# A change to a kernel

A Trainium2 kernel in raw Bass. Each change is traced through the code before it is run; then its result is given, and at the end why.

## The inputs

The reference program's inputs, by name, type and shape:

~~~text
x: float32 [4, 1024, 256]
ctx_1024: float32 [4, 77, 256]
g_xattn: float32 [2]
g_ffn: float32 [2]
L0_xattn_Wq: float32 [256, 256]
L0_xattn_Wk: float32 [256, 256]
L0_xattn_Wv: float32 [256, 256]
L0_xattn_Wo: float32 [256, 256]
L0_xattn_bo: float32 [256]
L0_ffn_w1: float32 [1024, 256]
L0_ffn_b1: float32 [1024]
L0_ffn_w2: float32 [256, 1024]
L0_ffn_b2: float32 [256]
L1_xattn_Wq: float32 [256, 256]
L1_xattn_bq: float32 [256]
L1_xattn_Wk: float32 [256, 256]
L1_xattn_bk: float32 [256]
L1_xattn_Wv: float32 [256, 256]
L1_xattn_bv: float32 [256]
L1_xattn_Wo: float32 [256, 256]
L1_xattn_bo: float32 [256]
L1_ffn_Wr: float32 [8, 256]
L1_ffn_W1: float32 [8, 1024, 256]
L1_ffn_b1: float32 [8, 1024]
L1_ffn_W2: float32 [8, 256, 1024]
L1_ffn_b2: float32 [8, 256]
~~~

## The kernel

This version passes the check below. Parts that the changes do not touch are left out, as marked.

~~~python
import numpy as np
import concourse.bass as bass
from concourse import mybir
from contextlib import ExitStack
F32, F16, BF16 = mybir.dt.float32, mybir.dt.float16, mybir.dt.bfloat16
I32, U16 = mybir.dt.int32, mybir.dt.uint16
ACT, ALU, AX = mybir.ActivationFunctionType, mybir.AluOpType, mybir.AxisListType
P = 128
B, S, D = 4, 1024, 256
NT = B * S // P
TB = S // P
GT = 4
GN = GT * P
NG = NT // GT
KC = D // P
H, HD, NK = 16, 16, 77
# ... lines 17 to 19 left out
ROWS = [min(P, FK - P * c) for c in range(NC5)]
HEAD0 = [min(P * c // NK, HG - 3) for c in range(NC5)]
VW = HD + 1
M = 1024
MC = M // P
E, TOPK = 8, 2
ST = 256
NST = (B * S * TOPK + E * (ST - 1)) // ST
NSP = NST + 3
NSC = NSP * ST // P
ROWW = 2 * D + 2 * E
WS = 32.0
MAGIC = 1.5 * 2.0 ** 23
HALF, MAGIC_H = 1536.0, MAGIC + 0x6600
LN_EPS, RMS_EPS, Q_EPS = 1e-5, 1e-6, 1e-5
NPB = 4
LATE = 4
CODE0 = 0x0400
NPC = 4
PC = TOPK * NT // NPC
FAR = 65536.0
C_MASKK, C_MASKV, C_ONE = 0, HG, HG + 6 * NC5
C_CODE, C_IOTA, C_END = HG + 12 * NC5, HG + 12 * NC5 + NT, HG + 12 * NC5 + NT + P
H_IDF, H_IDB, H_UP, H_ONES, H_END = 0, P, 2 * P, 3 * P, 4 * P
# ... lines 44 to 52 stand in the diff
    es = ExitStack()
    with es:
# ... lines 55 to 57 left out
        def sem(name):
            if name not in sems:
                sems[name] = es.enter_context(nc.semaphore(name))
            return sems[name]
        def after(engine, name, value):
            if not isinstance(value, int) or value > 0:
                engine.wait_ge(sem(name), value)
# ... lines 65 to 68 left out
        X = sb("X", [P, NT, D], F32)
        WE = sb("WE", [P, E, 8 * M], F16)
# ... lines 71 to 76 left out
        mhalf = sb("mhalf", [P, 8], F32)
        warm = sb("warm", [P, 1], F32)
        bcol = sb("bcol", [P, 4], F32)[:, :]
        AREA = 10900
        late = WE[:, E - LATE:E, :].rearrange("p e n -> p (e n)").bitcast(F32)
        area = sb("area", [P, AREA], F32)
# ... lines 83 to 99 left out
        ps = es.enter_context(nc.psum_tensor("ps", [P, 8, 512], F32))
        idf = k16[:, H_IDF:H_IDF + P].bitcast(F16)
# ... lines 102 to 115 left out
        V = ar.take([B, KC * NC5, 6 * VW], F16)
# ... lines 117 to 141 left out
        cxt = pr.take([KC, B * NK])
        KT = pr.take([2, KC, B * NK], F16)
# ... lines 144 to 149 stand in the diff
        fw.l, fw.a = LATE * 4 * M, 4 * M
        fraw = fw.take([2, KC * M])
        w1q = fw.take([KC, M], F16)
# ... lines 153 to 173 left out
        assert fx.a <= 8 * M and fr.a == 0 and fr.l <= pr0
        fsq = fr.take([M], BF16)
        ra = Arena()
# ... lines 177 to 192 stand in the diff
        desc = ra.take([E])
        top, top_s = ra.take([TOPK, NT]), ra.take([NT])
        wts = ra.take([3, NT])
        pos, phi = ra.take([TOPK * NT]), ra.take([TOPK * NT])
# ... lines 197 to 207 stand in the diff
        xall = X[:].rearrange("p t d -> p (t d)")
        hid = xall[:, 0:4096].bitcast(F16).rearrange("p (a w n) -> p a w n", a=2, w=2)
        gel = xall[:, 4096:6144].rearrange("p (q n) -> p q n", q=4)
        b2t = xall[:, 6144:8192].rearrange("p (e n) -> p e n", e=E)
        ohL = [xall[:, b * 1024:(b + 1) * 1024].bitcast(F16).rearrange("p (n i) -> p n i", i=PC) for b in range(2)]
        ohH = [xall[:, 2048 + b * 1024:2048 + b * 1024 + PC * NSC // 2].bitcast(F16).rearrange("p (n i) -> p n i", i=PC) for b in range(2)]
# ... lines 214 to 219 stand in the diff
        block = es.enter_context(nc.Block())
        S0, PV0, WF, WT = 0, 2, 4, 6
        def due(t, lag, first):
# ... lines 223 to 233 stand in the diff
            dst = wstg[:, ch, :] if ch < 2 else wstg[:, ch, :].rearrange("p (c n) -> p c n", c=4)
            src = w[ch * P:(ch + 1) * P, :] if ch < 2 else w[(ch - 2) * 4 * P:(ch - 1) * 4 * P, :].rearrange("(c p) n -> p c n", p=P)
            engine.wait_ge(sem("wlo_done"), 4 * e + ch + 1)
            engine.dma_start(dst, src).then_inc(sem(f"w_in{ch}"), 16)
        @block.sync
        def _(sp):
            def layer_loads(l):
                w = attn_w[l].rearrange("w (c p) n -> p w c n", p=P)
                sp.dma_start(cxt, ctxT.rearrange("(c p) n -> p c n", p=P)).then_inc(sem("kv_in"), 16)
                sp.dma_start(wraw[:, 1:3], w[:, 1:3]).then_inc(sem("kv_in"), 16)
                sp.dma_start(bvr, attn_brow[l, 0:1, :]).then_inc(sem("kv_in"), 16)
                sp.dma_start(bcol, attn_bcol[l]).then_inc(sem("kv_in"), 16)
                if l == 0:
                    sp.dma_start(X[:, 0:GT, :], x[0, 0:GN].rearrange("(t p) d -> p t d", p=P)).then_inc(sem("x_in"), 16)
                    sp.dma_start(k32[:], c32).then_inc(sem("c_in"), 16)
                    sp.dma_start(k16[:], c16).then_inc(sem("c_in"), 16)
                    sp.dma_start(indt[:], ind).then_inc(sem("c_in"), 16)
                    sp.dma_start(gsr[:, 0:2], g_att.partition_broadcast(P)).then_inc(sem("c_in"), 16)
                    sp.dma_start(gsr[:, 2:4], g_ffn.partition_broadcast(P)).then_inc(sem("c_in"), 16)
                    sp.dma_start(b1t[:], eb1).then_inc(sem("c_in"), 16)
                sp.dma_start(wraw[:, 0], w[:, 0]).then_inc(sem("prep_in"), 16)
# ... lines 255 to 284 stand in the diff
            sp.dma_start(ladder, count.bitcast(F16).rearrange("p (n i) -> p n i", i=PC)).then_inc(sem("ladder_in"), 16)
            sp.wait_ge(sem("onehot_used"), NPC + 2)
            sp.dma_start(b2t, eb2.partition_broadcast(P)).then_inc(sem("b2_in"), 16)
            sp.wait_ge(sem("scattered"), 16 * 2 * NST)
        KV_DMAS, PREP_DMAS = 4, 4
        @block.tensor
        def _(pe):
            T = nc.tensor
            def prep(l):
                if l:
                    pe.wait_ge(sem("ffn_out"), NT)
# ... lines 296 to 455 left out
            def batch(l, b, first=False, last=False):
                before, behind = slots(query_jobs(l, 2 * b + 1, b, 1), None if first else out_jobs(l, 2 * b - 1))
                if first and l == 0:
                    behind.setdefault(5, []).append(weight_sums)
                half(l, 2 * b, b, 0, before, behind, b)
                front = None if last else query_jobs(l, 2 * b + 2, b + 1, 0)
                half(l, 2 * b + 1, b, 1, *slots(front, out_jobs(l, 2 * b)), None if last else b + 1)
            def attention(l):
# ... lines 464 to 466 left out
                xh, xl, q0, q1, mxs, mt = query_jobs(l, 0, 0, 0, first=True)
# ... lines 468 to 474 left out
                for job in (*mxs, mt):
                    job()
                pe.wait_ge(sem("kb_ready"), 3 * (l + 1))
# ... lines 478 to 487 stand in the diff
            def ffn():
                pe.wait_ge(sem("wq_ready"), 2)
                pe.wait_ge(sem("fb_in"), 32)
                def xq_t(b, v):
# ... lines 492 to 494 left out
                    dst = ps[:, 1, :].bitcast(F16).rearrange("p (c n) -> p c n", c=KC)
# ... lines 496 to 512 left out
                def hidden_t(k, t):
                    pe.wait_ge(sem("zz_ready"), k + 1)
                    pe.wait_ge(sem("hqT_ready"), k + 1)
                    dst = ps[:, TQ, :].bitcast(F16)
# ... lines 517 to 525 left out
                def batch(b, first=False, last=False):
                    for t in range(TB):
                        k = TB * b + t
                        hidden(b, t)
                        if t == 0:
                            xq_t(b, 1)
                        behind(k, t, first)
                        if not last and t == TB - 1:
                            xq_t(b + 1, 0)
# ... lines 535 to 539 left out
                xq_t(0, 0)
                for b in range(B):
# ... lines 542 to 573 stand in the diff
                for t in range(NT):
                    last = T.matmul(ps[:, RK, (t + 1) * E:(NT + 1) * E].rearrange("p (t e) -> p t e", e=E), onesb,
                                    Mb[:, t, :].unsqueeze(1).to_broadcast([P, NT - t, E]), start=False, stop=t == NT - 1, skip_group_check=True)
                last.then_inc(sem("rank_ps"), 1)
                for n in range(NPC):
                    pe.wait_ge(sem("onehot_ready"), n + 1)
                    for i in range(PC):
                        last = T.matmul(ps[:, 6, 0:NSC], ohL[n % 2][:, :, i], ohH[n % 2][:, :, i],
                                        start=n == 0 and i == 0, stop=n == NPC - 1 and i == PC - 1)
                    last.then_inc(sem("onehot_used"), 1)
# ... lines 584 to 590 stand in the diff
                    pe.wait_ge(sem(("gathered_even", "gathered_odd")[par]), 32 * (jh + 1))
                    pe.wait_ge(sem("xsT_ready"), j + 1)
                    dst = ps[:, XTB, :].bitcast(F16).rearrange("p (w c n) -> p w c n", w=2, c=KC)
                    for w in range(2):
                        for c in range(KC):
                            for s_ in range(2):
                                last = T.transpose(dst[:, w, c, s_ * P:(s_ + 1) * P], xgat[:, par, s_, w * D + c * P:w * D + (c + 1) * P], idf)
                    last.then_inc(sem("xsT_ps"), 1)
# ... lines 599 to 642 left out
        def _(act):
# ... lines 644 to 648 left out
                    act.wait_ge(sem("ffn_out"), NT)
# ... lines 650 to 666 left out
            def half(l, i, par, front, back):
                gi = i + NG * l
                qp = 1 - par
                def exp(n):
                    N = NSLOT * gi + n
                    rows = ROWS[n % NC5]
# ... lines 673 to 678 left out
                    A.activation(PT[0:rows, n % 2, :], src, ACT.Exp, scale=HD ** -0.5 / WS).then_inc(sem("p_ready"), 1)
                at = SLOTS["act"]
                for n in range(NSLOT):
# ... lines 682 to 684 left out
                    for m in range(KC):
                        if front and n == at[f"q{m}"]:
                            q_hi(gi + 1, qp, m)
                    if back and n == at["c"]:
# ... lines 689 to 694 stand in the diff
            def q_hi(gi, par, m):
                act.wait_ge(sem("q_ps"), KC * gi + m + 1)
                A.activation(qT[:, par, 0, m, :], ps[:, WF + m, :], ACT.Identity, bias=bcol[:, m:m + 1]).then_inc(sem("qhi_ready"), 1)
            def m_t(gi, par):
                act.wait_ge(sem("mxT_ps"), gi + 1)
                A.copy(mxT[:, par, :], ps[:, WF, :].bitcast(BF16)[:, 0:GN]).then_inc(sem("mxT_ready"), 1)
            def c_hi(gi):
                act.wait_ge(sem("cT_ps"), 2 * gi + 1)
                A.copy(cT[:, 0, :, :], ps[:, WT, :].bitcast(F16).rearrange("p (c n) -> p c n", c=KC)).then_inc(sem("cThi_ready"), 1)
            def batch(l, b, first=False, last=False):
                half(l, 2 * b, 0, True, not first)
                half(l, 2 * b + 1, 1, not last, True)
            def attention(l):
# ... lines 708 to 711 left out
                q_hi(g0, 0, 0)
# ... lines 713 to 722 stand in the diff
                    act.wait_ge(sem("xqT_ps"), 2 * b + v + 1)
                    A.activation(xqT[:, :, v * GN:(v + 1) * GN], ps[:, 1, :].bitcast(F16).rearrange("p (c n) -> p c n", c=KC), ACT.Copy,
                                 bias=-HALF).then_inc(sem("xqT_ready"), 1)
# ... lines 726 to 734 left out
                def hidden_t(k, t):
                    act.wait_ge(sem("hqT_ps"), k + 1)
                    A.activation(hqT[:, t % 2, :, :], ps[:, 6, :].bitcast(F16).rearrange("p (c n) -> p c n", c=MC), ACT.Copy,
                                 bias=-HALF).then_inc(sem("hqT_ready"), 1)
# ... lines 739 to 742 left out
                def batch(b, first=False, last=False):
                    for t in range(TB):
                        k = TB * b + t
                        if t == 0:
                            xq_copy(b, 1)
                        evacuate(k, t, first)
                        gelu(k, t)
                        multiply(k, t, first)
                        if not last and t == TB - 1:
                            xq_copy(b + 1, 0)
# ... lines 753 to 761 left out
                for b in range(B):
                    batch(b, first=b == 0, last=b == B - 1)
# ... lines 764 to 793 stand in the diff
            def experts():
                act.wait_ge(sem("ex_ready"), 1)
                def gelu(j):
                    e = act.value_load(exi[0:1, j:j + 1] if isinstance(j, int) else exi[0:1, bass.ds(j, 1)], min_val=0, max_val=E - 1)
                    for q in range(4):
                        act.wait_ge(sem("eh_ps"), 4 * j + q + 1)
                        act.wait_ge(sem("hlo_ready"), 4 * j + q + 1)
                        for v in range(2):
                            last = A.activation(gel[:, q, v * ST:(v + 1) * ST], ps[:, 1 + q, v * ST:(v + 1) * ST], ACT.Gelu,
                                                bias=b1t[:, bass.ds(e * MC + 2 * q + v, 1)], scale=1.0 / WS)
# ... lines 804 to 820 left out
        def _(dve):
            V_ = nc.vector
            base = [0, 0]
            def link(ins, wait=after):
                base[1] += 1
                ins.then_inc(sem("dve_link"), 1)
                wait(dve, "dve_link", base[0] + base[1])
            def loop(lo, hi, links, body):
                start = base[0] + base[1]
                with dve.Fori(lo, hi) as r:
                    r = dve.snap(r)
                    base[0], base[1] = r * links + (start - lo * links), 0
                    body(r)
                    assert base[1] == links, base[1]
                base[0], base[1] = start + (hi - lo) * links, 0
# ... lines 836 to 902 left out
            def attend(gi, g):
# ... lines 904 to 906 left out
                for u in range(2):
                    ins = V_.reciprocal(rec[:, u], pv[u][:, :, :, HD])
                link(ins)
                for u in range(2):
                    dst = cx[:, 2 * u:2 * u + 2, g * P:(g + 1) * P].rearrange("p t (h v) -> p t h v", v=HD)
                    for t in range(2):
                        ins = V_.tensor_tensor(dst[:, t], pv[u][:, t, :, 0:HD],
# ... lines 914 to 921 left out
            def add_out(l, gi, i, u):
# ... lines 923 to 925 left out
                V_.scalar_tensor_tensor(xt, ps[:, WT + u, :].rearrange("p (t d) -> p t d", t=2), gsc[:, GA[l]:GA[l] + 1], xt,
                                        ALU.mult, ALU.add).then_inc(sem("att_out"), 1)
            def router_stats(gi, i):
                dve.wait_ge(sem("att_out"), 2 * gi + 2)
                for t in range(GT):
# ... lines 931 to 936 stand in the diff
                buf = (NSLOT * par + n) % NPB
                V_.tensor_tensor(PP[0:rows, buf, 1, :], PT[0:rows, n % 2, :], PP[0:rows, buf, 0, :],
                                 ALU.subtract).then_inc(sem("plo_dve"), 1)
            def ternary():
# ... lines 941 to 944 left out
                def sums_end():
                    V_.tensor_reduce(wsm[:, 1:2], fraw[:, 1, :], AX.X, ALU.add, apply_absolute_value=True).then_inc(sem("w_sums"), 1)
# ... lines 947 to 954 left out
                def stored(w):
                    dst = (w1q, w2q)[w].rearrange("p c n -> p (c n)")
# ... lines 957 to 959 left out
            def rows(b, t):
                return X[:, b * TB + t, :] if isinstance(b, int) else X[:, bass.ds(b * TB + t, 1), :]
# ... lines 962 to 994 left out
            WEIGHTS_AT = (0, 2, 4, 7)
# ... lines 996 to 1028 left out
            def batch(l, b, first=False, last=False):
                extra = ternary() if first and l == 0 else {}
                if last and l == 0:
                    extra = {(0, 3): [lambda: front(0, "stats"), lambda: front(0, "moments")],
# ... lines 1033 to 1038 stand in the diff
                V_.memset(one1, 1.0).then_inc(sem("one_set"), 1)
                if l == 0:
# ... lines 1041 to 1049 left out
                    dve.wait_ge(sem("x_in1"), 16)
                norm_stats(NG * l + 1, 1)
# ... lines 1052 to 1062 stand in the diff
                    router_stats(gi, NG - 1)
            def ffn():
# ... lines 1065 to 1076 left out
                def add(k, t, b):
# ... lines 1078 to 1080 left out
                    V_.scalar_tensor_tensor(xt, ps[:, (7, 0)[t % 2], 0:D], D2[:, t % 4:t % 4 + 1], xt, ALU.mult, ALU.add).then_inc(sem("ffn_out"), 1)
                def batch(b, first=False, last=False):
                    for t in range(TB):
                        k = TB * b + t
                        behind(k, t, b, first)
                        if t in WEIGHTS_AT:
                            ch = WEIGHTS_AT.index(t)
                            dve.wait_ge(sem(f"w_in{ch}"), 16 * (b + 1))
                            c0 = (ch // 2) * 4 * M + (ch % 2) * M
                            link(V_.tensor_scalar(WE[:, b, c0:c0 + M], wstg[:, ch, :], WS, None, ALU.mult))
                            V_.tensor_scalar(wstg[:, ch, :], wstg[:, ch, :], WS, None, ALU.mult).then_inc(sem("whi_done"), 1)
                        for part, of in () if last else FRONT_AT.get(t, ()):
                            front(b + 1, part, of)
                def behind(k, t, b, first=False):
# ... lines 1095 to 1098 left out
                    if due(t, lag, first):
                        add(k - lag, (t - lag) % TB, b if t >= lag else b - 1)
                dve.sem_inc(sem("hqT_ready"), 1)
                for b in range(B):
                    batch(b, first=b == 0, last=b == B - 1)
# ... lines 1104 to 1151 stand in the diff
            def choices(ap):
                return ap.unsqueeze(2).to_broadcast([P, NT, E])
            def whole(ap):
                link(V_.tensor_scalar(ap, ap, MAGIC, None, ALU.add))
# ... lines 1156 to 1196 left out
                dve.wait_ge(sem("x_out"), 16 * NG)
# ... lines 1198 to 1219 left out
            def experts():
                def cols(ap, j):
                    return ap[:, bass.ds(2 * j, 2)]
                def rows_t(j, par):
                    dve.wait_ge(sem("xsT_ps"), j + 1)
                    after(dve, "eh_ps", 4 * j - 4)
                    V_.tensor_copy(xsT[:, par], ps[:, 0, :].bitcast(F16).rearrange("p (w c n) -> p w c n", w=2, c=KC)).then_inc(sem("xsT_ready"), 1)
# ... lines 1227 to 1256 left out
                e0 = expert_of(0)
# ... lines 1258 to 1263 left out
                V_.tensor_copy(gather_now[:, 1], cols(gidx, 3)).then_inc(sem("gidx_ready"), 1)
                def pair(r):
                    for u in range(2):
# ... lines 1267 to 1269 left out
                        V_.tensor_copy(gather_now[:, u], cols(gidx, j + 4)).then_inc(sem("gidx_ready"), 1)
                        output(j, u, expert_of(j))
                        take_gates(j + 2, u, expert_of(j + 2))
                dve.wait_ge(sem("b2_in"), 16)
                pair(0)
# ... lines 1275 to 1282 stand in the diff
            dve.sem_inc(sem("ey_done"), 2)
            dve.sem_inc(sem("ey_ps"), 2)
            dve.sem_inc(sem("hlo_ready"), 4)
            dve.sem_inc(sem("pv_free"), 2)
            for n in sorted({lo_split(n)[:2] for n in range(NSLOT)}):
                dve.sem_inc(sem(n[0]), n[1])
            dve.sem_inc(sem("pv_ps"), NPB)
            V_.memset(mhalf[:], -0.5).then_inc(sem("half_set"), 1)
# ... lines 1291 to 1299 left out
        def _(pool):
            G = nc.gpsimd
            base = [0, 0]
            def link(ins):
                base[1] += 1
                ins.then_inc(sem("pool_link"), 1)
                hold(pool, "pool_link", base[0] + base[1])
            def loop(lo, hi, links, body):
                start = base[0] + base[1]
                with pool.Fori(lo, hi) as r:
                    r = pool.snap(r)
                    base[0], base[1] = r * links + (start - lo * links), 0
                    body(r)
                    assert base[1] == links, base[1]
                base[0], base[1] = start + (hi - lo) * links, 0
# ... lines 1315 to 1335 left out
            def scales(b, part):
                var = fmv[:, :, 1]
                if part == 0:
                    hold(pool, "fvar_ready", b + 1)
                    link(G.tensor_scalar(VE, var, LN_EPS, None, ALU.add))
                    G.tensor_tensor(RS_, VE, mhalf[:], ALU.pow).then_inc(sem("frs_ready"), 1)
                else:
                    hold(pool, "frs_ready", 2 * b + 1)
                    link(G.tensor_tensor(R2, RS_, RS_, ALU.mult))
                    link(G.tensor_tensor(R2, R2, var, ALU.mult))
                    link(G.tensor_scalar(R2, R2, RMS_EPS, None, ALU.add))
                    G.tensor_tensor(R2, R2, mhalf[:], ALU.pow).then_inc(sem("frs_ready"), 1)
            def half(l, i, par, stats_next, back, extra=None):
                gi = i + NG * l
                at = SLOTS["pool"]
                for n in range(NSLOT):
                    if n in at["lo"]:
                        rows = ROWS[n % NC5]
                        hold(pool, "p_ready", NSLOT * gi + n + 3)
                        buf = (NSLOT * par + n) % NPB
                        G.tensor_tensor(PP[0:rows, buf, 1, :], PT[0:rows, n % 2, :], PP[0:rows, buf, 0, :],
                                        ALU.subtract).then_inc(sem("plo_pool"), 1)
                    if back and n == at["c"]:
                        c_lo(gi - 1)
                    if stats_next and n == at["rsqrt"]:
                        rsqrt(gi + 2)
                    if back and n == at["bias"]:
# ... lines 1363 to 1372 stand in the diff
                pool.wait_ge(sem("half_set"), 1)
                rsqrt(NG * l)
                x_lo(NG * l)
# ... lines 1376 to 1384 stand in the diff
                hold(pool, "whi_done", 4 * e + ch + 1)
                c0 = (ch // 2) * 4 * M + (ch % 2) * M
                hi, lo = (WE[:, e, c:c + M] if isinstance(e, int) else WE[:, bass.ds(e, 1), c:c + M].rearrange("p a n -> p (a n)")
                          for c in (c0, c0 + 2 * M))
                G.tensor_tensor(lo, wstg[:, ch, :], hi, ALU.subtract).then_inc(sem("wlo_done"), 1)
            def ffn():
                pool.wait_ge(sem("fb2_ready"), 1)
                def bias(b, v):
# ... lines 1393 to 1404 left out
                def batch(b, first=False, last=False):
# ... lines 1406 to 1418 left out
                bias(0, 0)
                for b in range(B):
# ... lines 1421 to 1434 stand in the diff
                    hold(pool, "xsT_ps", j - 1)
                    hold(pool, "gate_ready", j - 1)
# ... lines 1437 to 1439 left out
                def scatter(j, par):
                    for s_ in range(2):
                        n = 2 * j + s_
                        hold(pool, "ey_out", n + 1)
# ... lines 1444 to 1451 stand in the diff
                gather(1, 1)
                gather(2, 0)
# ... lines 1454 to 1461 left out
            pool.sem_inc(sem("wlo_done"), 4)
# ... lines 1463 to 1523 left out
~~~

## The check

Each version is built for the chip and then run in the instruction-level simulator with its race detector on. The run must end, and the outputs must be finite and agree with the reference within bounds. A version can fail by a data race, a semaphore race, a deadlock, NaN or inf, wrong values, a read of memory that it has not written, or a refusal by the build. The simulator fills memory that was never written with NaN and refuses most reads of bytes that still belong to an earlier tile.

## Change 1, to the kernel above

~~~diff
--- before.py
+++ after.py
@@ -44,9 +44,9 @@
 LAGS = {"small": 1, "multiple": 1, "transpose": 3, "evacuate": 3, "project": 4, "add": 4}
 SLOTS = {
     "pe": {"xh": 0, "xl": 0, "q0": 1, "q1": 1, "max": (5, 6, 7, 8, 9, 10, 11, 12), "mt": 16, "ch": 10, "cl": 11, "p0": 14, "p1": 16},
-    "act": {"x": 0, "q0": 2, "q1": 2, "c": 7, "mt": 9},
+    "act": {"x": 0, "q0": 2, "q1": 2, "c": 7, "mt": 9, "late": {1: ((0, 0),), 3: ((1, 0), (0, 1)), 4: ((1, 1), (0, 2)), 5: ((1, 2), (0, 3)), 6: ((1, 3),)}},
     "dve": {"x": 1, "q0": 3, "q1": 3, "max": (3, 3, 3, 4, 4, 5, 6, 7), "stats": 1, "attend": 4, "c": 6, "out": 9, "norm": 6},
-    "pool": {"c": 4, "rsqrt": 4, "bias": 5, "x": 7, "lo": (0, 1, 2, 3, 5, 7, 9)},
+    "pool": {"c": 4, "rsqrt": 4, "bias": 5, "x": 7, "late": {6: (0, 1), 8: (2, 3)}, "lo": (0, 1, 2, 3, 5, 7, 9)},
 }
 def build(nc, x, ctxT, g_att, g_ffn, attn_w, attn_bcol, attn_brow, fw1, fb1, fw2, fb2,
           wr, ew1, eb1, ew2, eb2, c32, c16, ind, selk, count, out):
@@ -144,6 +144,12 @@
         bvr = pr.take([D], F32, 1)
         one1 = pr.take([P], F32, 1)
         bosr = pr.take([D])
+        early = WE[:, 0:E - LATE, :].rearrange("p e n -> p (e n)").bitcast(F32)
+        lraw = [[z[:, k * M:(k + 1) * M] for k in range(2)] for z in (early, area[:, 4 * M:6 * M])]
+        lsplit = [[z[:, k * M:(k + 1) * M].bitcast(F16).rearrange("p (w n) -> p w n", w=2) for k in range(2)]
+                  for z in (early[:, 2 * M:4 * M], area[:, 8 * M:10 * M])]
+        LP = 4
+        LC = M // LP
         fr = Arena()
         wstg = area[:, 0:4 * M].rearrange("p (c n) -> p c n", c=4)
         fw = Arena()
@@ -177,16 +183,15 @@
         ra.l = LATE * 4 * M
         ra.a = 4 * M
         xr = ra.take([2, GT, 2 * D], F16)
-        xrT = ra.take([2, KC, GN], F16)
+        xrT0 = ra.take([2, KC, GN], F16)
         xsT0 = ra.a
         xsT = ra.take([2, 2, KC, ST], F16)
         rxn = area[:, xsT0:xsT0 + GT * D].rearrange("p (t d) -> p t d", t=GT)
-        rst = area[:, xsT0 - NT * 6:xsT0].rearrange("p (t s) -> p t s", s=6)
-        rmv, rrs = ra.take([NT, 2]), ra.take([NT])
-        wrr = ra.take([KC, E])
-        wrs = ra.take([2, KC, E], F16)
+        ra.a = 8 * M + 2 * NT + NT + 4 * E
         lg = ra.take([NT, E])
         oh = ra.take([TOPK, NT, E])
+        xrT1 = area[:, ra.a:ra.a + KC * GN].bitcast(F16).rearrange("p (a c n) -> p a c n", a=2, c=KC)
+        xrT = (xrT0, xrT1)
         ta, tb = ra.take([NT, E]), ra.take([NT, E])
         gates = ra.take([NT, E])
         Mb = ra.take([NT, E], BF16)
@@ -197,11 +202,17 @@
         cnt, nb, base_e = (ra.take([E]) for _ in range(3))
         ce, ce2 = ra.take([E]), ra.take([E])
         idh = ra.take([NSC], F16)
+        rmv = area[:, ra.a:ra.a + 2 * NT].rearrange("p (t s) -> p t s", s=2)
+        rrs = area[:, ra.a + 2 * NT:ra.a + 3 * NT]
+        rst = area[:, ra.a + 3 * NT:ra.a + 9 * NT].rearrange("p (t s) -> p t s", s=6)
+        assert 9 * NT <= 4 * NSC
         idn, idt = ra.take([NSC]), ra.take([NSC])
         gidx, sidx = ra.take([NSC]).bitcast(I32), ra.take([NSC]).bitcast(I32)
         exf, exi = ra.take([NSP]), ra.take([NSP]).bitcast(I32)
         gather_now, scatter_now = ra.take([2, 2]).bitcast(I32), ra.take([2, 2]).bitcast(I32)
         gcur = ra.take([2, 2])
+        wrr = ra.take([KC, E])
+        wrs = ra.take([2, KC, E], F16)
         xgat = area[:, 4 * M:4 * M + 2 * 2 * (ROWW // 2)].bitcast(F16).rearrange("p (a s n) -> p a s n", a=2, s=2)
         xgf = area[:, 4 * M:4 * M + 2 * 2 * (ROWW // 2)].rearrange("p (a s n) -> p a s n", a=2, s=2)
         yb = area[:, 0:4 * D].rearrange("p (a s n) -> p a s n", a=2, s=2)
@@ -214,6 +225,7 @@
         pos16, phi16, code16 = (xall[:, a:a + n // 2].bitcast(F16) for a, n in ((4800, TOPK * NT), (4832, TOPK * NT), (4864, NT)))
         ladder = xall[:, 5120:6144].bitcast(F16).rearrange("p (n i) -> p n i", i=PC)
         cmpb = xall[:, 4096:4096 + NSP * E].rearrange("p (j e) -> p j e", e=E)
+        lated = nc.dram_tensor("late", (LATE, P, 8 * M), F16, kind="Internal").ap()
         rowsd = nc.dram_tensor("rows", (B * S, ROWW), U16, kind="Internal").ap()
         def low_halves(ap):
             return ap.bitcast(F16).rearrange("p (n two) -> p n two", two=2)[:, :, 0]
@@ -223,11 +235,16 @@
             return (t >= lag or not first) and t - TB < lag
         NSLOT = KC * NC5
         HB = (2, 4)
+        RT, LGB = (4, 2), 1
+        EARLY_ROWS = (NG - 3) * GT
         assert LATE == B and E == 2 * LATE and NG == 2 * LATE
         def lo_split(n):
             on_pool = SLOTS["pool"]["lo"]
             mine = [m for m in range(NSLOT) if (m in on_pool) == (n in on_pool)]
             return "plo_pool" if n in on_pool else "plo_dve", len(mine), mine.index(n) + 1
+        def chunk(e, ch):
+            w = (ew1, ew2)[ch // 2]
+            return w[e, ch * P:(ch + 1) * P, :] if ch < 2 else w[e, (ch - 2) * 4 * P:(ch - 1) * 4 * P, :].rearrange("(c p) n -> p c n", p=P)
         def load_weights(engine, e, ch):
             w = (ew1, ew2)[ch // 2]
             w = w[e, :, :] if isinstance(e, int) else w[bass.ds(e, 1), :, :].rearrange("a k n -> (a k) n")
@@ -255,30 +272,59 @@
                 sp.dma_start(wraw[:, 3], w[:, 3]).then_inc(sem("prep_in"), 16)
                 sp.dma_start(sel, selk.bitcast(F16)).then_inc(sem("prep_in"), 16)
                 sp.dma_start(bosr, attn_brow[l, 1, :].partition_broadcast(P)).then_inc(sem("prep_in"), 16)
+            def load_late(gi, k):
+                raw = lraw[gi // NG][k % 2]
+                dst = raw if k % 4 < 2 else raw.rearrange("p (c n) -> p c n", c=4)
+                after(sp, "late_lo", LP * (k - 1))
+                sp.dma_start(dst, chunk(E - LATE + k // 4, k % 4)).then_inc(sem(("late_in_even", "late_in_odd")[k % 2]), 16)
+            def store_late(gi, k):
+                sp.wait_ge(sem("late_lo"), LP * (k + 1))
+                sp.dma_start(lated[k // 4, :, :].rearrange("p (h a n) -> p h a n", h=2, a=2)[:, k % 4 // 2, :, k % 2 * M:(k % 2 + 1) * M],
+                             lsplit[gi // NG][k % 2]).then_inc(sem(("late_out_even", "late_out_odd")[k % 2]), 16)
+            xout = out.rearrange("(t p) d -> p t d", p=P)
+            def store_x(g):
+                t = slice(g * GT, (g + 1) * GT)
+                sp.wait_ge(sem("att_out"), 2 * NG + 2 * g + 2)
+                sp.dma_start(xout[:, t, :], X[:, t, :]).then_inc(sem("x_out"), 16)
             layer_loads(0)
             sp.dma_start(X[:, GT:TB, :], x[0, GN:].rearrange("(t p) d -> p t d", p=P)).then_inc(sem("x_in1"), 16)
             for b in range(1, B):
                 sp.dma_start(X[:, b * TB:(b + 1) * TB, :], x[b].rearrange("(t p) d -> p t d", p=P)).then_inc(sem("x_in2"), 16)
             sp.dma_start(fraw[:, 0, :].rearrange("p (c n) -> p c n", c=KC), fw1.rearrange("(c p) n -> p c n", p=P)).then_inc(sem("fw_in"), 16)
             sp.dma_start(fraw[:, 1, :].rearrange("p (c n) -> p c n", c=MC), fw2.rearrange("(c p) n -> p c n", p=P)).then_inc(sem("fw_in"), 16)
+            for k in range(2):
+                load_late(k, k)
+            store_late(0, 0)
             sp.wait_ge(sem("wq_ready"), 2)
             sp.dma_start(fb1c, fb1.partition_broadcast(P)).then_inc(sem("fb_in"), 16)
             sp.dma_start(fb2c, fb2.partition_broadcast(P)).then_inc(sem("fb_in"), 16)
+            for k in range(2, NG):
+                load_late(k, k)
+                store_late(k - 1, k - 1)
+            store_late(NG - 1, NG - 1)
             sp.wait_ge(sem("att_out"), 2 * NG)
             layer_loads(1)
             with sp.Fori(0, E - LATE) as e:
                 e = sp.snap(e)
                 for ch in range(4):
                     load_weights(sp, e, ch)
-            sp.wait_ge(sem("att_out"), 4 * NG)
-            sp.dma_start(wrr, wr.rearrange("(c p) e -> p c e", p=P)).then_inc(sem("wr_in"), 16)
-            xout = out.rearrange("(t p) d -> p t d", p=P)
+            sp.wait_ge(sem("ffn_out"), NT)
+            for g in range(NG):
+                load_late(NG + g, NG + g)
+                if g:
+                    store_late(NG + g - 1, NG + g - 1)
+                if g >= 2:
+                    store_x(g - 2)
+                if g == 2:
+                    sp.dma_start(wrr, wr.rearrange("(c p) e -> p c e", p=P)).then_inc(sem("wr_in"), 16)
+            store_late(2 * NG - 1, 2 * NG - 1)
+            store_x(NG - 2)
             rout = rowsd.rearrange("(t p) n -> p t n", p=P)
             for g in range(NG):
-                t = slice(g * GT, (g + 1) * GT)
                 sp.wait_ge(sem("rlo_ready"), g + 1)
-                sp.dma_start(rout[:, t, 0:2 * D], xr[:, g % 2].bitcast(U16)).then_inc(sem(("rows_even", "rows_odd")[g % 2]), 16)
-                sp.dma_start(xout[:, t, :], X[:, t, :]).then_inc(sem("x_out"), 16)
+                sp.dma_start(rout[:, g * GT:(g + 1) * GT, 0:2 * D], xr[:, g % 2].bitcast(U16)).then_inc(sem(("rows_even", "rows_odd")[g % 2]), 16)
+                if g == 1:
+                    store_x(NG - 1)
             sp.wait_ge(sem("gates_ready"), 1)
             sp.dma_start(rout[:, :, 2 * D:], gates.rearrange("p t e -> p (t e)").bitcast(U16).rearrange("p (t e) -> p t e", t=NT)).then_inc(sem("gates_out"), 16)
             sp.wait_ge(sem("x_out"), 16 * NG)
@@ -478,10 +524,8 @@
                 pe.wait_ge(sem("v_ready"), KC * B * (l + 1))
                 scores(l, 0, 0, 0, 0)
                 scores(l, 0, 0, 0, 1)
-                batch(l, 0, first=True)
-                with pe.Fori(1, B - 1) as b:
-                    batch(l, pe.snap(b))
-                batch(l, B - 1, last=True)
+                for b in range(B):
+                    batch(l, b, first=b == 0, last=b == B - 1)
                 for job in out_jobs(l, NG - 1):
                     job()
             TQ, YB = 6, (7, 0)
@@ -542,32 +586,33 @@
                     batch(b, first=b == 0, last=b == B - 1)
                 for n in range(LAGS["project"]):
                     behind(NT + n, TB + n)
-            RT, LGB, RK = (6, 7), 5, 4
+            RK = 4
             def router():
-                pe.wait_ge(sem("wr_split"), 1)
-                def group(g, par):
+                def rows_t(g):
                     pe.wait_ge(sem("rlo_ready"), g + 1)
                     for a in range(2):
-                        dst = ps[:, RT[a], :].bitcast(F16).rearrange("p (c n) -> p c n", c=KC)
+                        dst = ps[:, RT[g % 2] + a, :].bitcast(F16).rearrange("p (c n) -> p c n", c=KC)
                         for c in range(KC):
                             for t in range(GT):
-                                last = T.transpose(dst[:, c, t * P:(t + 1) * P], xr[:, par, t, a * D + c * P:a * D + (c + 1) * P], idf)
+                                last = T.transpose(dst[:, c, t * P:(t + 1) * P], xr[:, g % 2, t, a * D + c * P:a * D + (c + 1) * P], idf)
                         last.then_inc(sem("rT_ps"), 1)
-                    pe.wait_ge(sem("rThi_ready"), g + 1)
-                    pe.wait_ge(sem("rTlo_ready"), g + 1)
+                def logits(g):
+                    pe.wait_ge(sem("rT_ready"), 2 * g + 2)
                     pe.wait_ge(sem("lg_ready"), g + 1)
                     for t in range(GT):
                         n = 0
                         for a, w in ((0, 0), (0, 1), (1, 0)):
                             for c in range(KC):
-                                last = T.matmul(ps[:, LGB, t * E:(t + 1) * E], xrT[:, a, c, t * P:(t + 1) * P], wrs[:, w, c, :],
+                                last = T.matmul(ps[:, LGB, t * E:(t + 1) * E], xrT[g % 2][:, a, c, t * P:(t + 1) * P], wrs[:, w, c, :],
                                                 start=n == 0, stop=n == 5)
                                 n += 1
                     last.then_inc(sem("lg_ps"), 1)
-                with pe.Fori(0, NG // 2) as r:
-                    r = pe.snap(r)
-                    for u in range(2):
-                        group(2 * r + u, u)
+                rows_t(0)
+                pe.wait_ge(sem("wr_split"), 1)
+                for g in range(1, NG):
+                    rows_t(g)
+                    logits(g - 1)
+                logits(NG - 1)
             def dispatch():
                 pe.wait_ge(sem("m_ready"), 1)
                 T.matmul(ps[:, RK, 0:NT * E], upper, Mb.rearrange("p t e -> p (t e)"), start=True, stop=False, skip_group_check=True)
@@ -584,7 +629,8 @@
             XTB, H1, YB2 = 0, 1, (5, 6)
             def experts():
                 pe.wait_ge(sem("ex_ready"), 1)
-                pe.wait_ge(sem("wlo_done"), 4 * E + 4)
+                pe.wait_ge(sem("wlo_done"), 4 * (E - LATE) + 4)
+                pe.wait_ge(sem("late_loaded"), 16 * 4 * LATE)
                 def expert_of(j):
                     return pe.value_load(exi[0:1, j:j + 1] if isinstance(j, int) else exi[0:1, bass.ds(j, 1)], min_val=0, max_val=E - 1)
                 def rows_t(j, par, jh):
@@ -689,6 +735,18 @@
                         c_hi(gi - 1)
                     if front and n == at["mt"]:
                         m_t(gi + 1, qp)
+                    for step, q in at["late"].get(n, ()):
+                        late_hi(gi, step, q)
+            def late_hi(k, step, q):
+                raw = lraw[k // NG][k % 2][:, q * LC:(q + 1) * LC]
+                if step == 0:
+                    if q == 0:
+                        act.wait_ge(sem(("late_in_even", "late_in_odd")[k % 2]), 16 * (k // 2 + 1))
+                        after(act, ("late_out_even", "late_out_odd")[k % 2], 16 * (k // 2))
+                    A.mul(raw, raw, WS).then_inc(sem("late_scaled"), 1)
+                else:
+                    act.wait_ge(sem("late_scaled"), LP * k + q + 1)
+                    A.copy(lsplit[k // NG][k % 2][:, 0, q * LC:(q + 1) * LC], raw).then_inc(sem("late_hi"), 1)
             def x_hi(gi):
                 act.wait_ge(sem("xT_ps"), 2 * gi + 1)
                 A.copy(xT[:, 0, :, :], ps[:, WF, :].bitcast(F16).rearrange("p (c n) -> p c n", c=KC)).then_inc(sem("xThi_ready"), 1)
@@ -713,10 +771,8 @@
                 q_hi(g0, 0, 1)
                 late_keys()
                 m_t(g0, 0)
-                batch(l, 0, first=True)
-                with act.Fori(1, B - 1) as b:
-                    batch(l, act.snap(b))
-                batch(l, B - 1, last=True)
+                for b in range(B):
+                    batch(l, b, first=b == 0, last=b == B - 1)
                 c_hi(NG * (l + 1) - 1)
             def ffn():
                 def xq_copy(b, v):
@@ -764,30 +820,22 @@
                 for n in range(LAGS["evacuate"]):
                     evacuate(NT + n, TB + n)
                     multiply(NT + n, TB + n)
-            def split(e, ch):
-                act.wait_ge(sem("w_scaled"), 4 * (e - (E - LATE)) + ch + 1)
-                c0 = (ch // 2) * 4 * M + (ch % 2) * M
-                A.copy(WE[:, e, c0:c0 + M] if isinstance(e, int) else WE[:, bass.ds(e, 1), c0:c0 + M].rearrange("p a n -> p (a n)"),
-                       wstg[:, ch, :]).then_inc(sem("whi_done"), 1)
             def router():
-                act.wait_ge(sem("att_out"), 4 * NG)
-                e0 = E - LATE
-                load_weights(act, e0, 0)
-                load_weights(act, e0, 1)
-                def expert(e, g, last=False):
-                    for ch in range(4):
-                        if ch % 2 == 0:
-                            act.wait_ge(sem("rT_ps"), 2 * (g + ch // 2) + 1)
-                            A.copy(xrT[:, 0], ps[:, 6, :].bitcast(F16).rearrange("p (c n) -> p c n", c=KC)).then_inc(sem("rThi_ready"), 1)
-                        if not last or ch < 2:
-                            load_weights(act, e + (ch + 2) // 4, (ch + 2) % 4)
-                        act.wait_ge(sem(f"w_in{ch}"), 16 * (e + 1))
-                        A.mul(wstg[:, ch, :], wstg[:, ch, :], WS).then_inc(sem("w_scaled"), 1)
-                        split(e, ch)
-                with act.Fori(0, LATE - 1) as r:
-                    r = act.snap(r)
-                    expert(e0 + r, 2 * r)
-                expert(E - 1, NG - 2, last=True)
+                act.wait_ge(sem("late_out_even"), 16 * 2 * LATE)
+                act.wait_ge(sem("late_out_odd"), 16 * 2 * LATE)
+                def fetch(n):
+                    cols = slice(n % 4 * 2 * M, (n % 4 + 1) * 2 * M)
+                    act.dma_start(WE[:, E - LATE + n // 4, cols], lated[n // 4, :, cols]).then_inc(sem("late_loaded"), 16)
+                for g in range(NG):
+                    for a in range(2):
+                        act.wait_ge(sem("rT_ps"), 2 * g + a + 1)
+                        A.copy(xrT[g % 2][:, a], ps[:, RT[g % 2] + a, :].bitcast(F16).rearrange("p (c n) -> p c n", c=KC)).then_inc(sem("rT_ready"), 1)
+                    if g == 1:
+                        act.wait_ge(sem("att_out"), 4 * NG)
+                    if g:
+                        fetch(g - 1)
+                for n in range(NG - 1, 4 * LATE):
+                    fetch(n)
                 act.wait_ge(sem("tops_ready"), 1)
                 A.activation(wts[:, 0, :], wts[:, 0, :], ACT.Exp).then_inc(sem("exp_ready"), 1)
                 A.activation(warm[:], mhalf[:, 0:1], ACT.Gelu)
@@ -931,6 +979,31 @@
                     ins = V_.bn_stats(rst[:, t + GT * i, :] if isinstance(i, int) else rst[:, bass.ds(i * GT + t, 1), :],
                                       X[:, t + GT * i, :] if isinstance(i, int) else X[:, bass.ds(i * GT + t, 1), :])
                 ins.then_inc(sem("rst_ready"), 1)
+            def router_moments(t0, t1):
+                dve.wait_ge(sem("rst_ready"), t1 // GT)
+                for t in range(t0, t1):
+                    ins = V_.bn_aggr(rmv[:, t, :], rst[:, t, :])
+                ins.then_inc(sem("rvar_ready"), 1)
+            def router_weights():
+                dve.wait_ge(sem("wr_in"), 16)
+                link(V_.tensor_scalar(wrr, wrr, WS, None, ALU.mult))
+                link(V_.tensor_copy(wrs[:, 0], wrr))
+                V_.tensor_tensor(wrs[:, 1], wrr, wrs[:, 0], ALU.subtract).then_inc(sem("wr_split"), 1)
+            def router_rows(g):
+                par = g % 2
+                dve.wait_ge(sem("rrs_ready"), 1 if (g + 1) * GT <= EARLY_ROWS else 2)
+                after(dve, "rlo_ready", g)
+                for t in range(g * GT, (g + 1) * GT):
+                    ins = V_.tensor_scalar(rxn[:, t % GT, :], X[:, t, :], rmv[:, t, 0:1], rrs[:, t:t + 1], ALU.subtract, ALU.mult)
+                ins.then_inc(sem("rxn_ready"), 1)
+                if g < 2:
+                    dve.wait_ge(sem("late_lo"), LP * 2 * NG)
+                dve.wait_ge(sem("rxn_ready"), g + 1)
+                after(dve, ("rows_even", "rows_odd")[par], 16 * (g // 2))
+                after(dve, "rT_ps", 2 * (g - 1))
+                V_.tensor_copy(xr[:, par, :, 0:D], rxn).then_inc(sem("rhi_ready"), 1)
+                dve.wait_ge(sem("rhi_ready"), g + 1)
+                V_.tensor_tensor(xr[:, par, :, D:], rxn, xr[:, par, :, 0:D], ALU.subtract).then_inc(sem("rlo_ready"), 1)
             def p_lo(gi, par, n):
                 rows = ROWS[n % NC5]
                 dve.wait_ge(sem("p_ready"), NSLOT * gi + n + 3)
@@ -1033,6 +1106,8 @@
                              (0, 8): [lambda: front(0, "norm", FIRST), lambda: front(0, "norm", SECOND)],
                              (1, 1): [lambda: front(0, "peak"), lambda: front(0, "scale")],
                              (1, 4): [lambda: front(0, "round", FIRST), lambda: front(0, "round", SECOND)]}
+                if last and l:
+                    extra = {(0, 6): [lambda: router_moments(0, EARLY_ROWS), router_weights]}
                 half(l, 2 * b, 0, True, not last, not first, extra)
                 half(l, 2 * b + 1, 1, not last, not last, True, extra)
             def attention(l):
@@ -1052,11 +1127,14 @@
                 norm(NG * l + 1, 1)
                 if l == 0:
                     dve.wait_ge(sem("x_in2"), 48)
-                batch(l, 0, first=True)
-                loop(1, B - 1, 8, lambda b: batch(l, b))
-                batch(l, B - 1, last=True)
+                for b in range(B):
+                    batch(l, b, first=b == 0, last=b == B - 1)
                 gi = NG * (l + 1) - 1
+                if l:
+                    router_rows(0)
                 ctx_lo(gi)
+                if l:
+                    router_rows(1)
                 add_out(l, gi, NG - 1, 0)
                 add_out(l, gi, NG - 1, 1)
                 if l:
@@ -1104,48 +1182,18 @@
                 for n in range(LAGS["add"]):
                     behind(NT + n, TB + n, B - 1)
             def router():
-                dve.wait_ge(sem("att_out"), 4 * NG)
-                dve.wait_ge(sem("wr_in"), 16)
-                link(V_.tensor_scalar(wrr, wrr, WS, None, ALU.mult))
-                link(V_.tensor_copy(wrs[:, 0], wrr))
-                V_.tensor_tensor(wrs[:, 1], wrr, wrs[:, 0], ALU.subtract).then_inc(sem("wr_split"), 1)
-                dve.wait_ge(sem("rst_ready"), NG)
-                for t0, t1 in ((0, GT), (GT, NT)):
-                    for t in range(t0, t1):
-                        ins = V_.bn_aggr(rmv[:, t, :], rst[:, t, :])
-                    ins.then_inc(sem("rvar_ready"), 1)
-                dve.wait_ge(sem("rrs_ready"), 1)
-                def rows(g, par, r, between=lambda: None):
-                    after(dve, "rlo_ready", g)
-                    for t in range(GT):
-                        ins = V_.tensor_scalar(rxn[:, t, :], X[:, bass.ds(g * GT + t, 1), :].rearrange("p a d -> p (a d)"),
-                                               rmv[:, bass.ds(g * GT + t, 1), 0:1].rearrange("p a d -> p (a d)"), rrs[:, bass.ds(g * GT + t, 1)],
-                                               ALU.subtract, ALU.mult)
-                    ins.then_inc(sem("rxn_ready"), 1)
-                    between()
-                    dve.wait_ge(sem("rxn_ready"), g + 1)
-                    dve.wait_ge(sem(("rows_even", "rows_odd")[par]), 16 * (r + 1))
-                    V_.tensor_copy(xr[:, par, :, 0:D], rxn).then_inc(sem("rhi_ready"), 1)
-                    dve.wait_ge(sem("rhi_ready"), g + 1)
-                    V_.tensor_tensor(xr[:, par, :, D:], rxn, xr[:, par, :, 0:D], ALU.subtract).then_inc(sem("rlo_ready"), 1)
-                def row_lo_t(g):
-                    dve.wait_ge(sem("rT_ps"), 2 * g + 2)
-                    V_.tensor_copy(xrT[:, 1], ps[:, 7, :].bitcast(F16).rearrange("p (c n) -> p c n", c=KC)).then_inc(sem("rTlo_ready"), 1)
+                router_moments(EARLY_ROWS, NT)
                 def logits(g):
                     dve.wait_ge(sem("lg_ps"), g + 1)
-                    V_.tensor_scalar(lg[:, bass.ds(g * GT, GT), :], ps[:, 5, 0:GT * E].rearrange("p (t e) -> p t e", e=E), 1.0 / WS, None,
+                    V_.tensor_scalar(lg[:, g * GT:(g + 1) * GT, :], ps[:, LGB, 0:GT * E].rearrange("p (t e) -> p t e", e=E), 1.0 / WS, None,
                                      ALU.mult).then_inc(sem("lg_ready"), 1)
-                rows(0, 0, 0)
-                dve.wait_ge(sem("rrs_ready"), 2)
-                with dve.Fori(0, NG // 2 - 1) as r:
-                    r = dve.snap(r)
-                    rows(2 * r + 1, 1, r, lambda: row_lo_t(2 * r))
-                    logits(2 * r)
-                    rows(2 * r + 2, 0, r + 1, lambda: row_lo_t(2 * r + 1))
-                    logits(2 * r + 1)
-                rows(NG - 1, 1, NG // 2 - 1, lambda: row_lo_t(NG - 2))
+                for g in range(2, NG):
+                    router_rows(g)
+                    if g == 2:
+                        dve.wait_ge(sem("late_out_even"), 16 * 2 * LATE)
+                        dve.wait_ge(sem("late_out_odd"), 16 * 2 * LATE)
+                    logits(g - 2)
                 logits(NG - 2)
-                row_lo_t(NG - 1)
                 logits(NG - 1)
             def tiles(ap):
                 return ap.unsqueeze(1).to_broadcast([P, NT, E])
@@ -1275,8 +1323,6 @@
                 with dve.Fori(1, (NST - 1) // 2) as r:
                     pair(dve.snap(r))
                 output(NST - 1, (NST - 1) % 2, expert_of(NST - 1))
-            dve.sem_inc(sem("rows_even"), 16)
-            dve.sem_inc(sem("rows_odd"), 16)
             dve.sem_inc(sem("lg_ready"), 1)
             dve.sem_inc(sem("onehot_used"), 2)
             dve.sem_inc(sem("xsT_ready"), 1)
@@ -1363,10 +1409,23 @@
                         add_bias(gi - 1, i - 1)
                     if stats_next and n == at["x"]:
                         x_lo(gi + 2)
+                    for q in at["late"].get(n, ()):
+                        late_lo(gi, q)
                     for job in (extra or {}).get((par, n), ()):
                         job()
+            def late_lo(k, q):
+                pool.wait_ge(sem("late_hi"), LP * k + q + 1)
+                cols = slice(q * LC, (q + 1) * LC)
+                G.tensor_tensor(lsplit[k // NG][k % 2][:, 1, cols], lraw[k // NG][k % 2][:, cols], lsplit[k // NG][k % 2][:, 0, cols],
+                                ALU.subtract).then_inc(sem("late_lo"), 1)
+            def router_rsqrt(n, t0, t1):
+                pool.wait_ge(sem("rvar_ready"), n + 1)
+                link(G.tensor_scalar(rrs[:, t0:t1], rmv[:, t0:t1, 1], LN_EPS, None, ALU.add))
+                G.tensor_tensor(rrs[:, t0:t1], rrs[:, t0:t1], mhalf[:, 0:1].to_broadcast([P, t1 - t0]), ALU.pow).then_inc(sem("rrs_ready"), 1)
             def batch(l, b, first=False, last=False):
-                extra = {(0, 5): [lambda: scales(0, 0), lambda: scales(0, 1)]} if last and l == 0 else {}
+                extra = {}
+                if last:
+                    extra = {(0, 7): [lambda: router_rsqrt(0, 0, EARLY_ROWS)]} if l else {(0, 5): [lambda: scales(0, 0), lambda: scales(0, 1)]}
                 half(l, 2 * b, 0, not last, not first, extra)
                 half(l, 2 * b + 1, 1, not last, True, extra)
             def attention(l):
@@ -1376,9 +1435,8 @@
                 prep(l)
                 rsqrt(NG * l + 1)
                 x_lo(NG * l + 1)
-                batch(l, 0, first=True)
-                loop(1, B - 1, 2, lambda b: batch(l, b))
-                batch(l, B - 1, last=True)
+                for b in range(B):
+                    batch(l, b, first=b == 0, last=b == B - 1)
                 c_lo(NG * (l + 1) - 1)
                 add_bias(NG * (l + 1) - 1, NG - 1)
             def weights_lo(e, ch):
@@ -1421,14 +1479,7 @@
                     batch(b, first=b == 0, last=b == B - 1)
                 weights_lo(E - LATE - 1, 3)
             def router():
-                for n, (t0, t1) in enumerate(((0, GT), (GT, NT))):
-                    pool.wait_ge(sem("rvar_ready"), n + 1)
-                    link(G.tensor_scalar(rrs[:, t0:t1], rmv[:, t0:t1, 1], LN_EPS, None, ALU.add))
-                    G.tensor_tensor(rrs[:, t0:t1], rrs[:, t0:t1], mhalf[:, 0:1].to_broadcast([P, t1 - t0]), ALU.pow).then_inc(sem("rrs_ready"), 1)
-                with pool.Fori(E - LATE, E) as e:
-                    e = pool.snap(e)
-                    for ch in range(4):
-                        weights_lo(e, ch)
+                router_rsqrt(1, EARLY_ROWS, NT)
             def experts():
                 def gather(j, par):
                     hold(pool, "gidx_ready", j + 1)
@@ -1444,8 +1495,8 @@
                         hold(pool, "scattered", 16 * n)
                         G.indirect_dma_start(out, bass.IndirectOffsetOnAxis(ap=scatter_now[:, par, s_:s_ + 1], axis=0), yb[:, par, s_, :], None,
                                              bounds_check=B * S - 1, oob_is_err=False, compute_op=ALU.add).then_inc(sem("scattered"), 16)
-                pool.wait_ge(sem("rows_even"), 16 * (NG // 2 + 1))
-                pool.wait_ge(sem("rows_odd"), 16 * (NG // 2 + 1))
+                pool.wait_ge(sem("rows_even"), 16 * (NG // 2))
+                pool.wait_ge(sem("rows_odd"), 16 * (NG // 2))
                 pool.wait_ge(sem("gates_out"), 16)
                 pool.wait_ge(sem("x_out"), 16 * NG)
                 gather(0, 0)
~~~

### Trace

1. Hunks in order.
 - SLOTS gains "late" steps for ACT and Pool.
 - New views are `early` (WE experts 0 to 3), `lraw` and `lsplit`.
 - The router arena is re-laid: `xrT0`, `xrT1`, `rmv`, `rrs`, `rst`, `wrr`, `wrs`.
 - DRAM `lated` and `chunk` are new; RT becomes (4, 2) and LGB becomes 1.
 - SP gets `load_late`, `store_late` and `store_x`.
 - The attention loops are unrolled on four engines.
 - The PE router is pipelined over banks 2 to 5 and 1.
 - ACT gets `late_hi` and `fetch`; the old `split` goes.
 - DVE router rows of groups 0 and 1 move into attention; Pool gets `late_lo` and `router_rsqrt`.
 - Two startup `sem_inc` on rows_even and rows_odd go, and the thresholds drop by 16.

2. Layout, in fp32 words of `area`. `xr` takes 4096 to 6144, `xrT0` to 7168, and `xsT`/`rxn` to 8192. `ra.a` = 8192+64+32+32 = 8320; `lg` runs to 8576 and `oh` to 9088; `xrT1` covers 9088 to 10112. Continuing, `Mb` ends at 9984, `phi` at 10312, `ce2` at 10352, and `idh` (NSC = 84) at 10394. `rst` ends at 10394+288 = 10682. `wrs` ends at 10858, below 10900. The assertion 288 <= 336 holds.

3. Do the router buffers meet the layer 1 late buffers? `lraw[1]` is 4096 to 6144, the same bytes as `xr`. `if g < 2: dve.wait_ge(sem("late_lo"), LP * 2 * NG)` needs 64, which is 16 chunks of 4, so the raw bytes are dead. `lsplit[1]` is 8192 to 10240, over `lg` and `xrT1`. ACT waits for both late_out semaphores at 128 before any `xrT` write. DVE waits for both before `logits(0)`. Each parity has eight stores of 16, which is 128.

4. Late pipeline, first trips. Chunk 0: SP loads `lraw[0][0]`; ACT waits for late_in_even 16, scales four quarters, copies hi; Pool subtracts to lo. `store_late(0, 0)` waits for late_lo 4. `load_late(2, 2)` waits for late_lo 4, so its raw buffer is free. ACT on chunk 2 waits for late_out_even 16, so the first store has left `lsplit[0][0]`. Chunk 7 waits for late_out_odd 48, which covers the stores of chunks 1, 3 and 5.

5. Could SP deadlock? In layer 0 the wait `wq_ready` 2 depends on the ternary work of batch 0, which needs only loads already issued. In layer 1 at g=7, SP waits for late_lo 56, late_lo 60 and att_out 28, all produced by halves in progress. Pool's last quarters come at slot 8, and DVE's wait for 64 sits after its own batch, so no printed cycle closes.

6. Early router statistics: EARLY_ROWS = 20. `router_moments(0, 20)` needs rst_ready 5, reached before half 6 of layer 1. Pool takes rvar_ready 1 one slot later. `wr_in` is issued at g=2. Groups 0 to 4 need rrs_ready 1 and the others need 2; the condition `(g + 1) * GT <= EARLY_ROWS` agrees.

7. PE router. `rows_t(2)` rewrites banks 4 and 5 after `logits(0)` waited for rT_ready 2, so ACT has read them. ACT rewrites `xrT[0]` for g=2 after rT_ps 5, incremented after `logits(0)`; the Trainium skill says matmuls complete in program order. `logits(g)` needs lg_ready g+1: the initial 1 serves g=0, then DVE supplies one per group. DVE's rows for g=2 wait for rT_ps 2 and rows_even 16. These counts close.

8. Final reload. ACT waits for att_out 32, then fetches into WE experts 4 to 7; late_loaded totals 16 x 16 = 256, as PE waits. The column mapping `h`, `a`, `n` gives hi at c0 and lo at c0+2M. wlo_done ends at 16+4 = 20, as waited. rows_even and rows_odd reach 64 each, as Pool waits.

9. Who protects the layer 0 late buffers when FFN begins? `lsplit[0]` is `early[:, 2 * M:4 * M]`, which is WE[:, 0] fp16 columns 4M to 8M. Buffer 0 covers 4M to 6M, buffer 1 covers 6M to 8M. In FFN batch 0, `WEIGHTS_AT` puts chunk 2 at t=4: c0 = 4M, and `WE[:, b, c0:c0 + M]` is written by DVE. Pool's `lo` goes to 6M to 7M. Those bytes are the sources of `store_late(6, 6)` and `store_late(7, 7)`.

10. Is either store waited for before then? Waits on late_out are ACT's in `late_hi`, ACT's router and DVE's router. For chunk 6 the value is 48, the store of chunk 4; for 7 likewise that of chunk 5. The value 64 is first asked at chunks 8 and 9, which belong to layer 1, after FFN. SP issues `store_late(NG - 1, NG - 1)` and goes on to att_out, `layer_loads(1)` and the weight loads without waiting for late_out. Unseen FFN lines are unchanged, so none can name this new semaphore.

11. Does another wait order it indirectly? DVE waits for w_in2 16, of a later DMA on the same SP queue. That proves the store was issued, and late_lo 32 on SP covers the raw reads of step 4. For the store's own read of SBUF, the Trainium skill's DMA page says a later descriptor completing on one queue of one engine implies earlier ones finished reading, yet it names the completion semaphore as the ordering an author has. Queue order may thus protect silicon when both transfers use the same engines. A detector built on semaphores sees DVE's and Pool's writes against an open DMA read. In layer 1 the code does not lean on queue order: it adds late_out waits although the rows_even wait came from a later DMA on that queue.

12. Weighing: slots, counts, banks and layout close. What remains is the write to WE[:, 0] columns 4M to 8M in the FFN, unordered by any semaphore with the stores of chunks 6 and 7. The bytes would probably be right in time, so wrong values are unlikely; a race report is the likely first failure. Doubt remains over whether the detector credits queue order. The forecast is a data race.

Verdict before the run: it fails with a data race (chance of passing: 32 in 100).

### Result

The version passed the check. It also gave the right result on a Trainium2 chip.

## Why change 1 passed

A near version failed with a data race:

~~~text
RaceCondition: Single-core race (core 0)
WRITE(area) without proper synchronization with prior op WRITE(area) which is DVE instruction #1243, but this WRITE is only synchronized with DVE instructions through #1234.
Prior Instruction I-11862 : DVE BNStats wait:S[att_out]>=32 out=[dt.float32@area_set+7144:[[10900, 128], [1, 6]]] in=[dt.float32@X_set+7168:[[8192, 128], [1, 256]]] 
Current Instruction I-9430 : ACT TensorCopy wait:S[rT_ps]>=2 out=[dt.float16@area_set+13312:[[21800, 128], [1, 1024]]] in=[dt.float16@ps_set+5120:[[8192, 128], [1, 1024]]]  update:S[rT_ready]++1
~~~

From that version to this one:

~~~diff
--- before.py
+++ after.py
@@ -188,5 +188,4 @@
         xsT = ra.take([2, 2, KC, ST], F16)
         rxn = area[:, xsT0:xsT0 + GT * D].rearrange("p (t d) -> p t d", t=GT)
-        rst = area[:, xsT0 - NT * 6:xsT0].rearrange("p (t s) -> p t s", s=6)
         ra.a = 8 * M + 2 * NT + NT + 4 * E
         lg = ra.take([NT, E])
@@ -206,5 +205,6 @@
         rmv = area[:, ra.a:ra.a + 2 * NT].rearrange("p (t s) -> p t s", s=2)
         rrs = area[:, ra.a + 2 * NT:ra.a + 3 * NT]
-        assert 3 * NT <= 2 * NSC
+        rst = area[:, ra.a + 3 * NT:ra.a + 9 * NT].rearrange("p (t s) -> p t s", s=6)
+        assert 9 * NT <= 4 * NSC
         idn, idt = ra.take([NSC]), ra.take([NSC])
         gidx, sidx = ra.take([NSC]).bitcast(I32), ra.take([NSC]).bitcast(I32)
@@ -821,9 +821,4 @@
                     evacuate(NT + n, TB + n)
                     multiply(NT + n, TB + n)
-            def split(e, ch):
-                act.wait_ge(sem("w_scaled"), 4 * (e - (E - LATE)) + ch + 1)
-                c0 = (ch // 2) * 4 * M + (ch % 2) * M
-                A.copy(WE[:, e, c0:c0 + M] if isinstance(e, int) else WE[:, bass.ds(e, 1), c0:c0 + M].rearrange("p a n -> p (a n)"),
-                       wstg[:, ch, :]).then_inc(sem("whi_done"), 1)
             def router():
                 act.wait_ge(sem("late_out_even"), 16 * 2 * LATE)
@@ -1006,4 +1001,5 @@
                 dve.wait_ge(sem("rxn_ready"), g + 1)
                 after(dve, ("rows_even", "rows_odd")[par], 16 * (g // 2))
+                after(dve, "rT_ps", 2 * (g - 1))
                 V_.tensor_copy(xr[:, par, :, 0:D], rxn).then_inc(sem("rhi_ready"), 1)
                 dve.wait_ge(sem("rhi_ready"), g + 1)
~~~

The place most easily broken is the router's overlap with layer 1 attention. `router_rows(0)` now precedes the final `add_out`, so PE and ACT can handle group 0 while DVE still computes statistics for group 7.

In the near version `rst` was `area[:, xsT0 - NT * 6:xsT0]`, words 6976 to 7168, inside `xrT0` (6144 to 7168). The message names that pair. The BNStats writes `area` word 7144, which is row tile 28 (X offset 7168 = 28 x 256), after att_out 32. The ACT copy from bank 5 writes fp16 13312, words 6656 to 7168, after only rT_ps 2. That wait reaches group 0's rows, not the later statistics.

The passing version puts `rst` at `area[:, ra.a + 3 * NT:ra.a + 9 * NT]`, words 10490 to 10682, clear of `xrT0`, `xrT1` and `lsplit[1]`. It overlays `idt`, `gidx` and `sidx`, which belong to the later dispatch stage. In the original kernel the old overlay was safe: `dve.wait_ge(sem("rst_ready"), NG)` and all `bn_aggr` preceded any row.

`after(dve, "rT_ps", 2 * (g - 1))` also orders group 2's rewrite of `xr[0]` behind PE's transposes; its absence alone was not run. The deciding rule comes from the message: a write must be synchronized with another engine's prior write to the same bytes.

The trace in hindsight. Steps 11 and 12 went wrong. Steps 9 and 10 rightly find no `late_out` wait between `store_late(6, 6)` or `store_late(7, 7)` and FFN's writes to `WE[:, 0]`. Step 11 then quotes the rule that closes this and discounts it. DVE's `dve.wait_ge(sem(f"w_in{ch}"), 16 * (b + 1))` waits for a load issued later on the same SP queue. Both transfers span 128 partitions, so k = 16 on the same engines, and the DMA page guarantees that earlier descriptors have finished reading. Only a read needed protecting. It was assumed that the detector ignores this; the pass shows no report, so likely it credits queue order. The extra waits in layer 1 prove nothing: ACT's router waits are needed because its fetch needs the stores' writes landed, and DVE's, before `lg` overwrites `lsplit[1]`, guard only a read, but a wait that may be redundant does not show that queue order is ignored.

Step 2 computed the ranges that separate `rst` from `xrT0` but never asked which are live together, and never named the `idt`, `gidx` and `sidx` overlay. Step 7 cited the rT_ps wait for g=2 without saying that it keeps the rewrite of `xr[0]` behind PE's transposes.

To carry over. When a stage is moved to overlap an earlier one, recheck every scratch overlay whose safety came from the old order. For an SBUF rewrite after a DMA read, check whether a waited-for later DMA on the same queue and the same engines already proves that read finished.
